# A change to a kernel

A Trainium2 kernel in raw Bass. Each change is traced through the code before it is run; then its result is given, and at the end why.

## The inputs

From the reference program:

~~~python
kernel_name = 'mk_conv_preact_d4_conv_nchw16_29c659'
~~~

The reference program's inputs, by name, type and shape:

~~~text
x: float32 [1, 16, 2048, 2048]
L0_conv_weights: float32 [15, 16, 16]
L0_conv_bias: float32 [15]
L1_conv_weights: float32 [15, 16, 16]
L1_conv_bias: float32 [15]
L2_conv_weights: float32 [15, 16, 16]
L2_conv_bias: float32 [15]
L3_conv_weights: float32 [15, 16, 16]
L3_conv_bias: float32 [15]
~~~

## The kernel

This version passes the check below. Parts that the changes do not touch are left out, as marked.

~~~python
import itertools
from contextlib import ExitStack
import numpy as np
import concourse.bass as bass
from concourse import mybir
LAYERS = 4
CH = 16
BLK = 128
PAIR = 2 * CH
SUB = 4
RANGE = 64
WROWS = 2
WIDE = PAIR * WROWS
COLS = BLK // WIDE
CHUNKS = RANGE // WROWS
REGIONS = CHUNKS // COLS
BANK_REGIONS = 4
MARKS = 2
DATA = PAIR * SUB
# ... lines 20 to 25 stand in the diff
ROWS = 6 * CH
FEATS = 5 * CH
EPS = 1e-5
U_, V_, E_, B_, P_, Q_ = (slice(CH * k, CH * k + CH) for k in range(6))
(D_DIA, D_GAM, D_TRACE, D_RHO, D_TOTAL, R_DIA, SWAP, R_GAM, SAME, S_DIA, S_GAM, ALL_TRACE, R_RHO, S_RHO,
 ALL_TOTAL) = range(15)
def quads(n):
    nb = n // BLK
    plain = {2 * J + e: [[(0, BLK, 2 * J + e, (J + k) % nb, False)] for k in range(1, nb // 2 + (J < nb // 2))]
             for J in range(nb) for e in range(2)}
    high, low = list(range(nb // 2)), list(range(nb // 2, nb))
    mixed = nb // 4
# ... lines 38 to 41 left out
    for J, K in couples:
        ranges = (2 * J, 2 * J + 1, 2 * K, 2 * K + 1)
        count = [len(plain[r]) for r in ranges]
# ... lines 45 to 52 left out
        for special, (r, use), (s, other) in ((tri[0], (2 * J, x), (2 * J + 1, 3 - x)),
                                              (rect, (2 * J, y), (2 * K + 1, 3 - y)),
                                              (tri[1], (2 * K, z), (2 * K + 1, 3 - z))):
# ... lines 56 to 75 left out
def lay_out(x):
# ... lines 77 to 81 left out
    row = np.arange(RANGE)[:, None]
    first_of = (0, DATA + MARKS * COLS)
    ranges = quad_ranges(n)
    for t, tile in enumerate(tiles):
        for lo, hi, r, J, half in tile:
            at = DATA + COLS * ranges[t // QUAD].index(r)
            v[t, lo:hi, :, at:at + COLS] = 1.0
            i, j = row + r * RANGE, J * BLK + np.arange(lo, hi)[None]
            for h, a in enumerate((x, xt)):
# ... lines 91 to 94 left out
                for e in range(2):
                    at = first_of[e] + h * CH * SUB
                    v[t, lo:hi, :, at:at + CH * SUB] = blk[:, :, e].reshape(hi - lo, RANGE // SUB // 2, CH * SUB)
    z = np.zeros((len(strips(n)), SUB, 2, CH, n), np.float32)
    for q, strip in enumerate(strips(n)):
        for at, g, j, width in strip:
            for h, a in enumerate((x, xt)):
                z[q, :, h, :, at:at + width] = a[:, SUB * g:SUB * g + SUB, j:j + width].transpose(1, 0, 2)
    v = v.reshape(len(tiles) // 2, 2, BLK, VW).transpose(0, 2, 1, 3)
    return np.ascontiguousarray(v).reshape(len(tiles) // 2, BLK, 2 * VW), *as_units(z.reshape(len(strips(n)), BLK, n))
def as_units(z):
    count, _, n = z.shape
    twos = z[:count - 1].reshape(count // 2, 2, BLK, n).transpose(0, 2, 1, 3)
    return np.ascontiguousarray(twos).reshape(count // 2, BLK, 2 * n), np.ascontiguousarray(z[count - 1, :, 0:n // 2])
def put_back(twos_out, half_out, diag_out, n):
    count = len(strips(n))
    o = np.zeros((count, BLK, n), np.float32)
    o[:count - 1] = twos_out.reshape(count // 2, BLK, 2, n).transpose(0, 2, 1, 3).reshape(count - 1, BLK, n)
    o[count - 1, :, 0:n // 2] = half_out
    o = o.reshape(count, SUB, 2, CH, n)
    upper = np.zeros((CH, n, n), np.float32)
    lower = np.zeros((CH, n, n), np.float32)
    for q, strip in enumerate(strips(n)):
        for at, g, j, width in strip:
            upper[:, SUB * g:SUB * g + SUB, j:j + width] = o[q, :, 0, :, at:at + width].transpose(1, 0, 2)
            lower[:, SUB * g:SUB * g + SUB, j:j + width] = o[q, :, 1, :, at:at + width].transpose(1, 0, 2)
    i = np.arange(n)
# ... lines 122 to 127 stand in the diff
    sub_of, half, chan_of = part // PAIR, part // CH % 2, part % CH
    v_half, v_chan = part % WIDE // (CH * WROWS), part // WROWS % CH
    v_sub = part % WROWS * COLS + part // WIDE
    sign = np.where(half == 0, 1., -1.)
    v_sign = np.where(v_half == 0, 1., -1.)
    r, o = np.arange(ROWS)[:, None], np.arange(ROWS)[None]
    same_group = (r % CH) // 2 == (o % CH) // 2
    energy = np.array([.5, .5, .5 / n, -.5 / n, .5, .5])
    centre = np.array([.5, 0, .5 / n, -.5 / n, 0, 0])
# ... lines 137 to 139 left out
    def gram_place(first, weight):
        m = np.zeros((BLK, FEATS))
        m[:, first:first + CH] = (v_chan[:, None] == np.arange(CH)) * -weight[:, None] / n
        return m
    def channel_spread(first, weight):
        m = np.zeros((FEATS, BLK))
        m[first:first + CH] = own_chan.T * weight / 2
        return m
# ... lines 148 to 153 stand in the diff
        "pair": ((v_half * CH + v_chan)[:, None] == np.arange(PAIR)) / n,
        "mean": np.full((BLK, BLK), 1. / n),
        "gram_p": gram_place(3 * CH, one),
        "gram_q": gram_place(4 * CH, v_sign),
        "dia_scale": np.broadcast_to(np.where(f < 4 * CH, 1., -1.) / (2. * n * n), (BLK, FEATS)),
        "blocks": blocks,
        "block_scale": blocks * np.where(f < 3 * CH, 1. / n, -.5 / n),
        "feat_scale": np.where(f < 3 * CH, 1., .5)[:, None],
# ... lines 162 to 164 left out
        "state": np.concatenate([eye(CH, FEATS), eye(CH, FEATS, CH), eye(CH, FEATS, 2 * CH), eye(CH, FEATS, 2 * CH),
                                 eye(CH, FEATS, 3 * CH), eye(CH, FEATS, 4 * CH)]),
        "state_t": np.concatenate([eye(CH, FEATS), eye(CH, FEATS, CH), eye(CH, FEATS, 2 * CH), eye(CH, FEATS, 2 * CH),
                                   eye(CH, FEATS, 3 * CH), eye(CH, FEATS, 4 * CH)]).T,
# ... lines 169 to 171 left out
    }
    where, at = {}, 0
    blob = np.zeros((BLK, sum(v.shape[1] for v in pieces.values())), np.float32)
    for name, v in pieces.items():
        blob[:v.shape[0], at:at + v.shape[1]] = v
# ... lines 177 to 183 stand in the diff
    sums = n // 2 // PAIR
    groups = n // SUB
    per_block = BLK // SUB
    tiles = pair_tiles(n)
    spans = quad_ranges(n)
    _, late_block, late_quads = quads(n)
# ... lines 190 to 193 left out
    order = [(u, k, q) for u, unit in enumerate(units) for k, q in enumerate(unit)]
# ... lines 195 to 198 left out
    with ctx:
        def sb(name, shape, dt=F32):
            return ctx.enter_context(nc.sbuf_tensor(name, shape, dt))
        def sem(name):
            return ctx.enter_context(nc.semaphore(name))
# ... lines 204 to 209 left out
        after = min(V_SLOTS * VW // n, 8) // 2
# ... lines 211 to 221 left out
        def stored(d, turn):
            return 16 * (turn if d >= BY_STRIP else turn - 1 + stores_of(d))
        def strip_buf(u, k):
            return home(u)[0] if units[u] == (half_strip,) else home(u)[0][:, k * n:(k + 1) * n]
        const = sb("const", [BLK, const_f32.shape[1]])
        col_sum = sb("col_sum", [BLK, nb, PAIR])
        row_sum = sb("row_sum", [BLK, groups])
        row_term = row_sum
        stage_buf = sb("stage", [BLK, max(2 * REGIONS * (WIDE + MARKS), n)])
        stage = stage_buf[:, 0:2 * REGIONS * (WIDE + MARKS)].rearrange("p (s m w) -> p s m w", s=2, m=REGIONS)
        col_term = stage_buf[:, 0:n]
        shared = sb("shared", [BLK, REGIONS * WIDE + nb * FEATS])
        gram_all = shared[:, 0:REGIONS * WIDE].rearrange("p (m w) -> p m w", m=REGIONS)
        f1 = shared[:, REGIONS * WIDE:].rearrange("p (b f) -> p b f", b=nb)
        f2 = shared[0:FEATS, REGIONS * WIDE + nb * FEATS - n:]
        dia_sb = shared[:, 0:quarter]
        gram = sb("gram", [BLK, WIDE])
# ... lines 239 to 246 stand in the diff
        state_t = sb("state_t", [FEATS, ROWS])
        mean_row = sb("mean_row", [1, ROWS])
        m80 = sb("m80", [1, 2, FEATS])
        m_col = sb("m_col", [FEATS, 1])
        normed = sb("normed", [97, FEATS + 1])
        feat_sum = sb("feat_sum", [BLK, 3 * CH])
        rs = sb("rs", [BLK, 2, FEATS])
        phi = sb("phi", [FEATS, FEATS])
        prod = sb("prod", [ROWS, FEATS])
        col = sb("col", [ROWS, 8])
        mixer = sb("mixer", [BLK, SUB, PAIR])
        coef = sb("coef", [FEATS, 5, CH])
        coef_t = sb("coef_t", [FEATS, SUB, PAIR])
        krow = sb("krow", [1, CH])
# ... lines 261 to 281 stand in the diff
            return half.rearrange("p b (m w) -> p b m w", m=BANK_REGIONS)
        late = slice(late_block * per_block, (late_block + 1) * per_block)
        dia_acc = ps[0:FEATS, 0, 512 - FEATS:512]
        def c(name):
            rows, at, width = where[name]
            return const[0:rows, at:at + width]
        ident, sub = c("ident"), c("sub")
        def chunk(s, k, marked):
            eight, odd = divmod(k // COLS, 2)
            at = DATA if odd and marked else DATA + MARKS * COLS if odd else 0
            wide = WIDE + MARKS if marked else WIDE
            first = s * VW + eight * EIGHT + at
            return early[:, first:first + wide * COLS].rearrange("p (e b) -> p e b", b=COLS)[:, :, k % COLS]
        def pairs_of(s):
            got = vbuf[:, s]
            return bass.AP(got.tensor, got.offset, [list(got.ap[0]), [SUB, PAIR], [EIGHT, RANGE // SUB // 2],
                                                    [DATA + MARKS * COLS, 2], [1, SUB]])
        v_in = [sem(f"v_in{s}") for s in range(V_SLOTS // 2)]
        z_in = [sem(f"z_in{s}") for s in range(TWOS + 1)]
        z_out = [sem(f"z_out{s}") for s in range(TWOS + 1)]
        const_in, dia_loaded, weights_in = sem("const_in"), sem("dia_loaded"), sem("weights_in")
        dia_scaled, dia_multiplied, dia_cov_done = sem("dia_scaled"), sem("dia_multiplied"), sem("dia_cov_done")
        gram_done, summed, sum_added = sem("gram_done"), sem("summed"), sem("sum_added")
# ... lines 305 to 311 stand in the diff
        terms_ready, col_term_done, row_term_done = sem("terms_ready"), sem("col_term_done"), sem("row_term_done")
        mixed, finished = sem("mixed"), sem("finished")
        half_mixed, half_finished = sem("half_mixed"), sem("half_finished")
        dia_ready, dia_taken, dia_out = sem("dia_ready"), sem("dia_taken"), sem("dia_out")
        block = ctx.enter_context(nc.Block())
        @block.sync
# ... lines 318 to 326 stand in the diff
                    sp.wait_ge(gram_done, t - V_SLOTS + 2)
                    sp.wait_ge(summed, t - V_SLOTS + 2)
# ... lines 329 to 337 stand in the diff
            sp.dma_start(half_buf, half).then_inc(z_in[TWOS], 16)
            sp.wait_ge(gram_done, len(tiles))
            sp.wait_ge(summed, len(tiles))
            for d in range(own_twos, TWOS):
                load(d)
            sp.wait_ge(from_pe, 1)
            load(own_twos - 1)
            for d in range(TWOS, half_strip // 2):
                sp.wait_ge(z_out[d % TWOS], stored(d % TWOS, d // TWOS))
                load(d)
            for s in range(TWOS):
                sp.wait_ge(z_out[s], stored(s, len(range(s, half_strip // 2, TWOS))))
            sp.wait_ge(z_out[TWOS], 16)
            sp.wait_ge(dia_out, 16 * 4)
        @block.gpsimd
        def _(pool):
            own = [0]
            def link(ins):
                own[0] += 1
                ins.then_inc(pool_own, 1)
                pool.wait_ge(pool_own, own[0])
            def add_quad(q):
                got = stage[:, q % 2].rearrange("p (m e) w -> p m e w", e=2)
                total = gram_all[:, :, 0:WIDE].rearrange("p (m e) w -> p m e w", e=2)
                pool.wait_ge(gram_staged, q + 1)
                if q:
                    pool.wait_ge(rows_added, q)
                for k, r in enumerate(spans[q]):
                    rows = row_sum[:, r * REGIONS:(r + 1) * REGIONS].rearrange("p (m e) -> p m e", e=2)
                    for e in range(2):
                        last = nc.gpsimd.tensor_tensor(rows[:, :, e], rows[:, :, e],
                                                       got[:, :, e, k if e else WIDE + k], ALU.add)
# ... lines 370 to 376 stand in the diff
                if q:
                    pool.wait_ge(gram_added, q)
                for e in range(2):
                    at = MARKS if e else 0
                    last = nc.gpsimd.tensor_tensor(total[:, :, e], total[:, :, e], got[:, :, e, at:at + WIDE], ALU.add)
                last.then_inc(gram_added, 1)
# ... lines 383 to 450 stand in the diff
                    pool.wait_ge(sum_added, t)
                blocks = list(dict.fromkeys(piece[3] for piece in tile))
                for J in blocks:
                    lo = min(piece[0] for piece in tile if piece[3] == J)
# ... lines 455 to 460 stand in the diff
            pool.wait_ge(gram_added, len(spans))
            left = REGIONS // 2
            while left:
                dst = gram_all[:, 0:left, 0:WIDE] if left > 1 else gram[:, :].unsqueeze(1)
                link(nc.gpsimd.tensor_tensor(dst, gram_all[:, 0:left, 0:WIDE], gram_all[:, left:2 * left, 0:WIDE], ALU.add))
                left //= 2
            g3 = gram[:, :].rearrange("p (c a) -> p c a", a=WROWS)
            link(nc.gpsimd.tensor_tensor(g3, g3, c("v_own").unsqueeze(1).to_broadcast([BLK, PAIR, WROWS]), ALU.mult))
            link(nc.gpsimd.tensor_tensor(gram_own[:, :], g3[:, :, 0], g3[:, :, 1], ALU.add))
            nc.gpsimd.tensor_tensor(rs[:, 0, 3 * CH:4 * CH], gram_own[:, 0:CH], gram_own[:, CH:], ALU.add)
            nc.gpsimd.tensor_tensor(rs[:, 1, 4 * CH:], gram_own[:, 0:CH], gram_own[:, CH:], ALU.subtract).then_inc(rs_done, 1)
            pool.wait_ge(to_pe, 1)
# ... lines 473 to 478 stand in the diff
                    act.wait_ge(gram_added, q - 1)
# ... lines 480 to 498 stand in the diff
                            last = nc.scalar.activation(spread[:, first:end, a], row_sum[:, first:end], ACT.Copy,
                                                        scale=c("v_sub")[:, a:a + 1])
                    last.then_inc(spread_early, 1)
            def root(layer):
                act.wait_ge(root_in, layer + 1)
                nc.scalar.activation(col[:, 4:5], col[:, 3:4], ACT.Sqrt).then_inc(root_out, 1)
            root(0)
            act.wait_ge(f2_ready, 1)
            for b in range(banks):
                last = nc.scalar.activation(f2[:, b * BANK:(b + 1) * BANK], ps[0:FEATS, 4 + b, 0:BANK], ACT.Copy,
                                            scale=c("feat_scale"))
            last.then_inc(f2_done, 1)
            for layer in range(1, LAYERS):
                root(layer)
            for b in range(banks):
                act.wait_ge(terms_ready, 2 + b)
                nc.scalar.activation(col_term[:, b * BANK:(b + 1) * BANK], ps[:, 4 + b, 0:BANK],
                                     ACT.Copy).then_inc(col_term_done, 1)
            for p, (u, k, q) in enumerate(order):
                buf, s, _ = home(u)
                if p == 0:
                    act.wait_ge(half_finished, 1)
                    act.dma_start(twos_out[0][:, 0:n // 2], buf[:, 0:n // 2]).then_inc(z_out[s], 16)
                    act.wait_ge(finished, 1)
                    act.dma_start(twos_out[0][:, n // 2:n], buf[:, n // 2:n]).then_inc(z_out[s], 16)
                elif u < BY_STRIP:
                    act.wait_ge(finished, p + 1)
                    act.dma_start(twos_out[u][:, k * n:(k + 1) * n], strip_buf(u, k)).then_inc(z_out[s], 16)
                elif k == len(units[u]) - 1:
                    act.wait_ge(finished, p + 1)
                    act.dma_start(half_out if s == TWOS else twos_out[units[u][0] // 2], buf).then_inc(z_out[s], 16)
                if q == half_strip:
                    act.wait_ge(dia_taken, 1)
                    for m in range(4):
                        act.dma_start(out_dia[m], dia_sb[32 * m:32 * m + CH, :]).then_inc(dia_out, 16)
        @block.vector
        def _(dve):
            own = [0]
            def link(ins):
                own[0] += 1
                ins.then_inc(dve_own, 1)
                dve.wait_ge(dve_own, own[0])
            tt = nc.vector.tensor_tensor
            for t in range(len(tiles)):
                s = t % V_SLOTS
                dve.wait_ge(v_in[s // 2], 16 * (t // V_SLOTS + 1))
                if t >= sums:
                    dve.wait_ge(sum_added, t - sums + 1)
# ... lines 547 to 576 stand in the diff
            nc.vector.scalar_tensor_tensor(f1[:, :, 0:CH], col_sum[:, :, CH:], 1.0 / n, by_row[:, :, 0:CH],
                                           ALU.mult, ALU.add)
            link(nc.vector.scalar_tensor_tensor(f1[:, :, CH:2 * CH], col_sum[:, :, 0:CH], 1.0 / n, by_row[:, :, CH:],
                                                ALU.mult, ALU.add))
            nc.vector.tensor_reduce(feat_sum[:, 0:2 * CH], f1[:, :, 0:2 * CH].rearrange("p b c -> p c b"), AX.X,
                                    ALU.add).then_inc(to_pe, 1)
# ... lines 583 to 585 left out
            link(tt(f1[:, :, 0:3 * CH], f1[:, :, 0:3 * CH], mean.unsqueeze(1).to_broadcast([BLK, nb, 3 * CH]),
                    ALU.subtract))
            tt(f1[:, :, 3 * CH:4 * CH], f1[:, :, 0:CH], f1[:, :, CH:2 * CH], ALU.add)
            tt(f1[:, :, 4 * CH:], f1[:, :, 0:CH], f1[:, :, CH:2 * CH], ALU.subtract).then_inc(to_pe, 1)
            for k in range(2):
                nc.vector.tensor_copy(mean_row[:, 2 * k * CH:2 * (k + 1) * CH].rearrange("p (r c) -> p r c", r=2),
                                      mean[0:1, 2 * k * CH:(2 * k + 1) * CH].unsqueeze(1).to_broadcast([1, 2, CH]))
            nc.vector.tensor_copy(m80[:, 0, 3 * CH:4 * CH], mean[0:1, 0:CH])
            nc.vector.tensor_scalar(m80[:, 1, 3 * CH:4 * CH], mean[0:1, 0:CH], 2.0 * n, None,
                                    ALU.mult).then_inc(to_pe, 1)
# ... lines 596 to 599 left out
            tt(phi[:, :], phi[:, :], dia_cov[:, :], ALU.add).then_inc(to_pe, 1)
            pe_in, pe_out = 4, 3
            for layer in range(LAYERS):
# ... lines 603 to 606 left out
                nc.vector.tensor_reduce(col[:, 2:3], prod[:, :], AX.X, ALU.add).then_inc(to_pe, 1)
                dve.wait_ge(from_pe, pe_out + 2)
                nc.vector.tensor_scalar(col[:, 3:4], ps[0:ROWS, 2, 0:1], EPS, None, ALU.add).then_inc(root_in, 1)
                dve.wait_ge(root_out, layer + 1)
# ... lines 611 to 616 left out
                tt(normed[0:ROWS, FEATS:], col[:, 0:1], col[:, 5:6], ALU.mult).then_inc(to_pe, 1)
# ... lines 618 to 620 left out
                tt(state_t[:, :], state_t[:, :], ps[0:FEATS, 0, 256:256 + ROWS], ALU.add).then_inc(to_pe, 1)
# ... lines 622 to 628 left out
            nc.vector.tensor_copy(coef_t[:, :, :], coef[:, 0:2].rearrange("f h c -> f (h c)").unsqueeze(1).to_broadcast(
                [FEATS, SUB, PAIR])).then_inc(to_pe, 1)
            dve.wait_ge(from_pe, pe_out + 1)
            link(tt(krow[:, :], mean_row[:, U_], ps[0:1, 2, 0:CH], ALU.subtract))
            nc.vector.tensor_copy(k_all.rearrange("z (r c) -> z r c", c=CH),
                                  krow[:, :].unsqueeze(1).to_broadcast([1, BLK // CH, CH])).then_inc(to_pe, 1)
            tt(mixer[:, :, :], ps[:, 0, 0:PAIR].unsqueeze(1).to_broadcast([BLK, SUB, PAIR]),
               sub.unsqueeze(2).to_broadcast([BLK, SUB, PAIR]), ALU.mult).then_inc(to_pe, 1)
            dve.wait_ge(terms_ready, 1)
            link(nc.vector.tensor_copy(k_col[:, :], ps[:, 2, 64:65]))
            nc.vector.tensor_scalar(row_term[:, :], ps[:, 3, 0:groups], k_col[:, :], None, ALU.add).then_inc(row_term_done, 1)
            dve.wait_ge(row_term_done, 1)
            dve.wait_ge(col_term_done, banks)
            for p, (u, k, q) in enumerate(order):
                buf, first = strip_buf(u, k), 4 * (p % 2)
                acc = ps[:, first:first + banks, 0:BANK]
                if p == 0:
                    dve.wait_ge(half_mixed, 1)
                    nc.vector.scalar_tensor_tensor(
                        buf[:, 0:n // 2].rearrange("p (b w) -> p b w", w=BANK), acc[:, 0:banks // 2], row_term[:, 0:1],
                        col_term[:, 0:n // 2].rearrange("p (b w) -> p b w", w=BANK), ALU.add,
                        ALU.add).then_inc(half_finished, 1)
                dve.wait_ge(mixed, p + 1)
                for at, g, j, width in todo[q] if p else [(n // 2, 0, n // 2, n // 2)]:
                    done = 0
                    while done < width:
                        b, off = divmod(at + done, BANK)
                        rest = width - done
                        if off == 0 and rest >= BANK:
                            wide = rest // BANK
                            ins = nc.vector.scalar_tensor_tensor(
# ... lines 660 to 664 left out
                        else:
                            piece = min(BANK - off, rest)
                            ins = nc.vector.scalar_tensor_tensor(
# ... lines 668 to 671 left out
                if q == half_strip:
                    dve.wait_ge(dia_ready, 1)
                    for m in range(4):
                        last = nc.vector.tensor_copy(dia_sb[32 * m:32 * m + CH, :],
                                                     ps[32 * m:32 * m + CH, first + 3, 0:quarter])
                    last.then_inc(dia_taken, 1)
        @block.tensor
        def _(pe):
            mm = nc.tensor.matmul
            def quad(parity, turn):
                for slot in range(QUAD * parity, QUAD * parity + QUAD):
                    opens, closes = slot % QUAD == 0, slot % QUAD == QUAD - 1
                    if slot % 2 == 0:
                        pe.wait_ge(v_in[slot // 2], 16 * (turn + 1))
                    for k in range(CHUNKS):
                        m, lane = k // COLS, k % COLS * WIDE
                        last = mm(regions(parity)[lane:lane + WIDE, m // BANK_REGIONS, m % BANK_REGIONS],
                                  chunk(slot, k, False), chunk(slot, k, True),
                                  start=opens and m % BANK_REGIONS == 0,
                                  stop=closes and m % BANK_REGIONS == BANK_REGIONS - 1)
# ... lines 692 to 712 stand in the diff
                    last = mm(ps[64 * h:64 * h + 64, 0, b * PAIR:(b + 1) * PAIR],
                              spread[:, first:first + per_block // 2].rearrange("p g a -> p (g a)"),
                              c("pair"), start=True, stop=True)
                return last
            one = ident[0:1, 0:1]
            pe.wait_ge(gram_staged, len(spans) - 1)
            pe.wait_ge(spread_early, 1)
# ... lines 720 to 732 stand in the diff
                mm(cov, f1[:, b], f1[:, b], start=b == 0, stop=False)
            pe.wait_ge(to_pe, 3)
            mm(ps[0:ROWS, 0, 0:1], mean_row[:, :], one, start=True, stop=True)
            mm(ps[0:FEATS, 0, 1:2], m80[:, 0], one, start=True, stop=True)
            mm(cov, m80[:, 1], m80[:, 0], start=False, stop=False)
# ... lines 738 to 760 stand in the diff
                        last = nc.tensor.transpose(ps[0:FEATS, 4 + b * BLK // BANK, b * BLK % BANK:b * BLK % BANK + BLK],
                                                   f1[:, b], ident)
                    last.then_inc(f2_ready, 1)
                pe.wait_ge(to_pe, pe_in + 2)
                mm(ps[0:ROWS, 3, 0:FEATS], step_m[0:ROWS, layer], normed[0:ROWS, 0:FEATS], start=True, stop=True)
                mm(ps[0:ROWS, 3, FEATS:FEATS + 1], step_mean[:, layer], normed[:, FEATS:], start=True, stop=True)
                mm(ps[0:1, 2, 256:256 + ROWS], normed[:, FEATS:], step_mean[:, layer], start=True, stop=True)
# ... lines 768 to 774 stand in the diff
            mm(ps[:, 0, 0:CH], c("spread_q"), state_t[:, Q_], start=False, stop=True)
            mm(ps[:, 0, CH:PAIR], c("spread_p"), state_t[:, P_], start=True, stop=False)
            mm(ps[:, 0, CH:PAIR], c("spread_nq"), state_t[:, Q_], start=False, stop=True).then_inc(from_pe, 1)
            pe.wait_ge(to_pe, pe_in + 1)
            by_sub = f2.rearrange("f (g a) -> f g a", a=SUB)
            for a in range(SUB):
                mm(ps[PAIR * a:PAIR * a + PAIR, 3, 0:groups], coef[:, 1:3].rearrange("f h c -> f (h c)"), by_sub[:, :, a],
                   start=True, stop=True)
            pe.wait_ge(to_pe, pe_in + 2)
            mm(ps[:, 2, 64:65], k_all, one, start=True, stop=True).then_inc(terms_ready, 1)
            for b in range(banks):
                mm(ps[:, 4 + b, 0:BANK], coef_t[:, :, :].rearrange("f a m -> f (a m)"), f2[:, b * BANK:(b + 1) * BANK],
                   start=True, stop=True).then_inc(terms_ready, 1)
            pe.wait_ge(to_pe, pe_in + 3)
            for p, (u, k, q) in enumerate(order):
                buf, first = strip_buf(u, k), 4 * (p % 2)
                _, s, turn = home(u)
                width = sum(s_[3] for s_ in todo[q])
# ... lines 793 to 800 left out
                pe.wait_ge(z_in[s], 16 * (turn + 1))
# ... lines 802 to 808 left out
                if q == half_strip:
                    pe.wait_ge(ones_done, 1)
                    for m in range(4):
                        dst = ps[32 * m:32 * m + CH, first + 3, 0:quarter]
                        mm(dst, state_t[:, E_], f2[:, m * quarter:(m + 1) * quarter], start=True, stop=False)
                        last = mm(dst, mean_row[:, E_], ones[:, 0:quarter], start=False, stop=True)
                    last.then_inc(dia_ready, 1)
def kernel(x, **inputs):
# ... lines 817 to 820 left out
    def dram(name, a):
        arrays[name] = a
        aps[name] = nc.dram_tensor(name, a.shape, mybir.dt.from_np(a.dtype), kind="ExternalInput").ap()
        return aps[name]
    x = np.asarray(x)
    n = x.shape[2]
    nb = n // BLK
# ... lines 828 to 847 stand in the diff
~~~

## The check

Each version is built for the chip and then run in the instruction-level simulator with its race detector on. The run must end, and the outputs must be finite and agree with the reference within bounds. A version can fail by a data race, a semaphore race, a deadlock, NaN or inf, wrong values, a read of memory that it has not written, or a refusal by the build. The simulator fills memory that was never written with NaN and refuses most reads of bytes that still belong to an earlier tile.

## Change 1, to the kernel above

~~~diff
--- before.py
+++ after.py
@@ -20,6 +20,8 @@
 EIGHT = 2 * DATA + MARKS * COLS
 VW = RANGE // SUB // 2 * EIGHT
 QUAD = 4
+DIA_TURN = 3
+PLACE_FROM = 8
 HALF_AT = 16
 BY_STRIP = 2
 V_SLOTS = 2 * QUAD
@@ -122,6 +124,50 @@
     res = np.where((i[:, None] > i[None])[None], lower.transpose(0, 2, 1), upper)
     res[:, i, i] = diag_out.transpose(1, 0, 2).reshape(CH, n)
     return res[None]
+def matrix_terms(n):
+    U, V, E, B, P, Q = range(6)
+    step = np.zeros((6, 6, 15))
+    for row, rho, s, d, on_u, on_v in ((U, R_RHO, S_RHO, D_RHO, SAME, SWAP), (V, R_GAM, S_GAM, D_GAM, SWAP, SAME)):
+        step[row, U, [rho, on_u]] += 1
+        step[row, V, [s, on_v]] += 1
+        step[row, B, [rho, s]] += 1
+        step[row, E, [rho, s, d]] += 1
+    step[E, U, [R_RHO, R_GAM]] += 1 / n
+    step[E, V, [S_RHO, S_GAM]] += 1 / n
+    step[E, U, R_DIA] += 1
+    step[E, V, S_DIA] += 1
+    step[E, B] += step[E, U] + step[E, V]
+    step[E, E] += step[E, B]
+    step[E, E, [D_RHO, D_GAM]] += 1 / n
+    step[E, E, [D_DIA, SAME, SWAP]] += 1
+    step[B, U, [R_RHO, R_GAM]] -= 1 / n
+    step[B, V, [S_RHO, S_GAM]] -= 1 / n
+    step[B, B] += step[B, U] + step[B, V]
+    step[B, E] += step[B, B]
+    step[B, E, [D_RHO, D_GAM]] -= 1 / n
+    step[B, B, [SAME, SWAP]] += 1
+    step[P, P, [SAME, SWAP]] += 1
+    step[Q, Q, SAME] += 1
+    step[Q, Q, SWAP] -= 1
+    more = np.zeros((6, 6, 15))
+    for row, rho, s in ((U, R_RHO, S_RHO), (V, R_GAM, S_GAM), (E, R_DIA, S_DIA)):
+        more[row, U, s] += 1
+        more[row, V, rho] += 1
+    for o in (U, V, E, B):
+        more[U, o, ALL_TOTAL] += 1
+        more[E, o, ALL_TRACE] += 1
+        more[E, o, ALL_TOTAL] += 1 / n
+        more[B, o, ALL_TOTAL] -= 1 / n
+    more[U, E, D_TOTAL] += 1
+    more[E, E, D_TRACE] += 1
+    more[E, E, D_TOTAL] += 1 / n
+    more[B, E, D_TOTAL] -= 1 / n
+    for row, by in ((E, 1 / n), (B, -1 / n)):
+        more[row, U, [S_RHO, S_GAM]] += by
+        more[row, V, [R_RHO, R_GAM]] += by
+    def listed(a):
+        return [(o, k, a[:, o, k]) for o in range(6) for k in range(15) if a[:, o, k].any()]
+    return listed(step), listed(more)
 def constants(n):
     eye = np.eye
     part = np.arange(BLK)
@@ -148,6 +194,7 @@
     one = np.ones(BLK)
     pieces = {
         "ident": eye(BLK),
+        "terms": np.repeat(np.array([by for part in matrix_terms(n) for _, _, by in part]).T, CH, axis=0),
         "sub": (sub_of[:, None] == np.arange(SUB)).astype(np.float64),
         "v_sub": (v_sub[:, None] == np.arange(SUB)).astype(np.float64),
         "v_own": (part[:, None] % WROWS == np.arange(WROWS)).astype(np.float64),
@@ -177,7 +224,7 @@
         where[name] = (v.shape[0], at, v.shape[1])
         at += v.shape[1]
     return blob, where
-def build(nc, n, v, twos, half, dia, dia_pair, weights, biases, const_f32, twos_out, half_out, out_dia, where):
+def build(nc, n, v, twos, half, dia, weights, biases, const_f32, twos_out, half_out, out_dia, where):
     F32 = mybir.dt.float32
     ALU, ACT, AX = mybir.AluOpType, mybir.ActivationFunctionType, mybir.AxisListType
     nb = n // BLK
@@ -239,8 +286,8 @@
         gram_own = sb("gram_own", [BLK, PAIR])
         dia_in = sb("dia_in", [BLK, nb, CH])
         dia_cov = sb("dia_cov", [FEATS, FEATS])
-        bias_sb = sb("bias_sb", [1, LAYERS, 15])
-        beta = sb("beta", [1, LAYERS])
+        bias_sb = sb("bias_sb", [97, LAYERS, 15])
+        beta = sb("beta", [97, LAYERS])
         step_m = sb("step_m", [97, LAYERS, ROWS])
         step_mean = sb("step_mean", [97, LAYERS, ROWS])
         state = sb("state", [ROWS, FEATS + 1])
@@ -261,21 +308,15 @@
         k_all = rs[0:1, :, :].rearrange("p r f -> p (r f)")[:, 0:BLK]
         k_col = sb("k_col", [BLK, 1])
         ones = col_sum[0:1, :, :].rearrange("p b c -> p (b c)")
-        wsize = LAYERS * 6 * ROWS
-        place_size = 2 * wsize + 4 * LAYERS * CH
-        early_size = place_size + LAYERS * 15 * CH + 2 * nb * FEATS + LAYERS * ROWS
-        early_slots = -(-(early_size + sums * PAIR) // n)
+        early_size = LAYERS * 16 * CH + 2 * nb * FEATS
+        early_slots = -(-(early_size + n // 2 + sums * PAIR) // n)
         early_use = ring_own[:, Z_OWN - early_slots:, :].rearrange("p s w -> p (s w)")
         part_sum = ring_own[:, Z_OWN - 1, n // 2:n // 2 + sums * PAIR].rearrange("p (s c) -> p s c", c=PAIR)
-        place_buf = early_use[0:CH, 0:place_size]
-        at = place_size + LAYERS * 15 * CH
-        wt = early_use[0:CH, place_size:at].rearrange("p (l k o) -> p l k o", l=LAYERS, k=15)
+        at = LAYERS * 15 * CH
+        wt = early_use[0:ROWS, 0:at].rearrange("p (k l o) -> p k l o", l=LAYERS, k=15)
         dia2 = early_use[:, at:at + nb * FEATS].rearrange("p (b f) -> p b f", f=FEATS)
         dia2s = early_use[:, at + nb * FEATS:at + 2 * nb * FEATS].rearrange("p (b f) -> p b f", f=FEATS)
-        brow = early_use[0:1, at + 2 * nb * FEATS:early_size].rearrange("p (l r) -> p l r", l=LAYERS)
-        place = [place_buf[:, m * wsize:(m + 1) * wsize].rearrange("p (l r o) -> p l r o", l=LAYERS, r=6)
-                 for m in range(2)]
-        wtmp = place_buf[:, 2 * wsize:place_size].rearrange("p (k l o) -> p k l o", k=4, l=LAYERS)
+        part_w = early_use[0:ROWS, at + 2 * nb * FEATS:at + 2 * nb * FEATS + LAYERS * CH].rearrange("p (l o) -> p l o", l=LAYERS)
         ps = ctx.enter_context(nc.psum_tensor("ps", [BLK, 8, 512], F32))
         def regions(q):
             half = ps[:, q % 2 * 4:q % 2 * 4 + 4, 0:BANK_REGIONS * (WIDE + MARKS)]
@@ -305,7 +346,9 @@
         gram_staged, gram_added, rows_added = sem("gram_staged"), sem("gram_added"), sem("rows_added")
         spread_early, spread_late = sem("spread_early"), sem("spread_late")
         rs_done, ones_done = sem("rs_done"), sem("ones_done")
-        place_done, matrices_in, beta_done = sem("place_done"), sem("matrices_in"), sem("beta_done")
+        matrices_in, biases_in = sem("matrices_in"), sem("biases_in")
+        mean_cleared = sem("mean_cleared")
+        dia_cleared, dia_built = sem("dia_cleared"), sem("dia_built")
         pool_own, dve_own = sem("pool_own"), sem("dve_own")
         to_pe, from_pe = sem("to_pe"), sem("from_pe")
         f2_ready, f2_done, root_in, root_out = sem("f2_ready"), sem("f2_done"), sem("root_in"), sem("root_out")
@@ -318,9 +361,6 @@
         def _(sp):
             def load(d):
                 sp.dma_start(two_buf[d % TWOS], twos[d]).then_inc(z_in[d % TWOS], 16)
-            for layer in range(LAYERS):
-                sp.dma_start(wt[:, layer], weights[layer].rearrange("k c o -> c k o")).then_inc(weights_in, 16)
-                sp.dma_start(bias_sb[:, layer], biases[layer].rearrange("(z k) -> z k", z=1)).then_inc(weights_in, 16)
             for t in range(0, len(tiles), 2):
                 s = t % V_SLOTS
                 if t >= V_SLOTS:
@@ -329,9 +369,8 @@
                 sp.dma_start(early[:, s * VW:(s + 2) * VW], v[t // 2]).then_inc(v_in[s // 2], 16)
                 if t == V_SLOTS - 2:
                     sp.dma_start(const[:, :], const_f32).then_inc(const_in, 16)
-                    sp.dma_start(dia2[:, :, :], dia_pair).then_inc(dia_loaded, 16)
                     sp.dma_start(dia_in[:, :, :], dia).then_inc(dia_loaded, 16)
-            sp.wait_ge(matrices_in, 16 * 13)
+            sp.wait_ge(matrices_in, 1)
             sp.wait_ge(dia_cov_done, 1)
             for d in range(own_twos - 1):
                 load(d)
@@ -370,7 +409,7 @@
                 last.then_inc(rows_added, 1)
                 if q == len(spans) - 1:
                     pool.wait_ge(rows_added, len(spans))
-                    pool.wait_ge(matrices_in, 16 * 13)
+                    pool.wait_ge(matrices_in, 1)
                     nc.gpsimd.tensor_tensor(spread[:, late], row_sum[:, late].unsqueeze(2).to_broadcast([BLK, per_block, SUB]),
                                             c("v_sub").unsqueeze(1).to_broadcast([BLK, per_block, SUB]),
                                             ALU.mult).then_inc(spread_late, 1)
@@ -383,68 +422,33 @@
             link(nc.gpsimd.memset(gram_all[:, :, :], 0.0))
             link(nc.gpsimd.memset(col_sum[:, :, :], 0.0))
             link(nc.gpsimd.memset(row_sum[:, :], 0.0))
-            pool.wait_ge(weights_in, 16 * 2 * LAYERS)
-            coefs, mean_coefs = place
-            def w(k):
-                return wt[:, :, k, :]
-            def put(dst, a, b, op=ALU.add):
-                link(nc.gpsimd.tensor_tensor(dst, a, b, op))
-            def neg(dst, a):
-                link(nc.gpsimd.tensor_scalar(dst, a, -1.0, None, ALU.mult))
-            link(nc.gpsimd.memset(coefs, 0.0))
-            link(nc.gpsimd.memset(mean_coefs, 0.0))
-            UR, VR, ER, BR, PR, QR = range(6)
-            for rb, (r, s_, d, on_u, on_v) in ((UR, (R_RHO, S_RHO, D_RHO, SAME, SWAP)),
-                                               (VR, (R_GAM, S_GAM, D_GAM, SWAP, SAME))):
-                put(coefs[:, :, rb, U_], w(r), w(on_u))
-                put(coefs[:, :, rb, V_], w(s_), w(on_v))
-                put(coefs[:, :, rb, B_], w(r), w(s_))
-                put(coefs[:, :, rb, E_], coefs[:, :, rb, B_], w(d))
-            tr, ts, td, tk = (wtmp[:, k] for k in range(4))
-            for tmp, a, b in ((tr, R_RHO, R_GAM), (ts, S_RHO, S_GAM), (td, D_RHO, D_GAM)):
-                put(tmp, w(a), w(b))
-            link(nc.gpsimd.tensor_scalar(wtmp[:, 0:3], wtmp[:, 0:3], 1.0 / n, None, ALU.mult))
-            link(nc.gpsimd.tensor_scalar(tk, w(ALL_TOTAL), 1.0 / n, None, ALU.mult))
-            eb = coefs[:, :, ER]
-            bb = coefs[:, :, BR]
-            put(eb[:, :, U_], w(R_DIA), tr)
-            put(eb[:, :, V_], w(S_DIA), ts)
-            put(eb[:, :, B_], eb[:, :, U_], eb[:, :, V_])
-            put(eb[:, :, E_], eb[:, :, B_], w(D_DIA))
-            put(eb[:, :, E_], eb[:, :, E_], td)
-            put(coefs[:, :, PR, P_], w(SAME), w(SWAP))
-            put(coefs[:, :, QR, Q_], w(SAME), w(SWAP), ALU.subtract)
-            both = coefs[:, :, PR, P_]
-            put(eb[:, :, E_], eb[:, :, E_], both)
-            neg(bb[:, :, U_], tr)
-            neg(bb[:, :, V_], ts)
-            put(bb[:, :, E_], bb[:, :, U_], bb[:, :, V_])
-            put(bb[:, :, B_], bb[:, :, E_], both)
-            put(bb[:, :, E_], bb[:, :, E_], td, ALU.subtract)
-            link(nc.gpsimd.tensor_copy(mean_coefs, coefs))
-            mb = mean_coefs
-            def more(rb, cols, a, op=ALU.add):
-                put(mb[:, :, rb, cols], mb[:, :, rb, cols], a, op)
-            for rb, r, s_ in ((UR, R_RHO, S_RHO), (VR, R_GAM, S_GAM), (ER, R_DIA, S_DIA)):
-                more(rb, U_, w(s_))
-                more(rb, V_, w(r))
-            for cols in (U_, V_, E_, B_):
-                more(UR, cols, w(ALL_TOTAL))
-                more(ER, cols, w(ALL_TRACE))
-                more(ER, cols, tk)
-                more(BR, cols, tk, ALU.subtract)
-            more(UR, E_, w(D_TOTAL))
-            more(ER, E_, w(D_TRACE))
-            more(ER, U_, ts)
-            more(ER, V_, tr)
-            more(BR, U_, ts, ALU.subtract)
-            more(BR, V_, tr, ALU.subtract)
-            link(nc.gpsimd.tensor_scalar(td, w(D_TOTAL), 1.0 / n, None, ALU.mult))
-            more(ER, E_, td)
-            own[0] += 1
-            nc.gpsimd.tensor_tensor(mb[:, :, BR, E_], mb[:, :, BR, E_], td, ALU.subtract).then_inc(pool_own, 1)
-            pool.wait_ge(pool_own, own[0])
-            nc.gpsimd.memset(col[:, 7:8], 0.0).then_inc(place_done, 1)
+            nc.gpsimd.memset(dia2[:, :, :], 0.0).then_inc(dia_cleared, 1)
+            pool.wait_ge(dia_cleared, 1)
+            def matrices():
+                step_terms, more_terms = matrix_terms(n)
+                by = c("terms")
+                pool.wait_ge(weights_in, 16)
+                pool.wait_ge(const_in, 16)
+                pool.wait_ge(mean_cleared, 1)
+                link(nc.gpsimd.memset(step_m[0:ROWS], 0.0))
+                yield
+                for i, (o, k, _) in enumerate(step_terms):
+                    dst = step_m[0:ROWS, :, o * CH:(o + 1) * CH]
+                    link(nc.gpsimd.tensor_scalar(part_w, wt[:, k], by[:, i:i + 1], None, ALU.mult))
+                    link(nc.gpsimd.tensor_tensor(dst, dst, part_w, ALU.add))
+                    if i % 2:
+                        yield
+                link(nc.gpsimd.tensor_copy(step_mean[0:ROWS], step_m[0:ROWS]))
+                yield
+                for i, (o, k, _) in enumerate(more_terms):
+                    j = len(step_terms) + i
+                    dst = step_mean[0:ROWS, :, o * CH:(o + 1) * CH]
+                    link(nc.gpsimd.tensor_scalar(part_w, wt[:, k], by[:, j:j + 1], None, ALU.mult))
+                    link(nc.gpsimd.tensor_tensor(dst, dst, part_w, ALU.add))
+                    if i % 2:
+                        yield
+                nc.gpsimd.drain().then_inc(matrices_in, 1)
+            between = matrices()
             for t, tile in enumerate(tiles):
                 pool.wait_ge(summed, t + 1)
                 if t:
@@ -455,6 +459,9 @@
                     hi = max(piece[1] for piece in tile if piece[3] == J)
                     last = nc.gpsimd.tensor_tensor(col_sum[lo:hi, J], col_sum[lo:hi, J], part_sum[lo:hi, t % sums], ALU.add)
                 last.then_inc(sum_added, 1)
+                if t >= PLACE_FROM:
+                    pool.wait_ge(sum_added, t + 1)
+                    next(between, None)
                 if t % QUAD == 1 and t > QUAD:
                     add_quad(t // QUAD - 1)
             add_quad(len(spans) - 1)
@@ -473,6 +480,8 @@
             nc.gpsimd.memset(ones, 1.0).then_inc(ones_done, 1)
         @block.scalar
         def _(act):
+            act.dma_start(wt[:, :, :, :].rearrange("p k l o -> p (k l o)"), weights).then_inc(weights_in, 16)
+            act.dma_start(bias_sb[96:97, :, :].rearrange("p l k -> p (l k)"), biases).then_inc(biases_in, 16)
             for q in range(len(spans)):
                 act.wait_ge(gram_done, QUAD * (q + 1))
                 if q >= 2:
@@ -480,19 +489,16 @@
                 nc.scalar.activation(stage[:, q % 2].rearrange("p (b m) w -> p b m w", m=BANK_REGIONS),
                                      regions(q), ACT.Copy).then_inc(gram_staged, 1)
                 if q == 1:
+                    act.wait_ge(dia_loaded, 16)
+                    act.wait_ge(dia_cleared, 1)
+                    for first in (3 * CH, 4 * CH):
+                        nc.scalar.activation(dia2[:, :, first:first + CH], dia_in[:, :, :], ACT.Copy).then_inc(dia_built, 1)
+                if q == DIA_TURN * 2 - 1:
                     act.wait_ge(dia_multiplied, 1)
                     nc.scalar.activation(dia_cov[:, :], dia_acc, ACT.Copy).then_inc(dia_cov_done, 1)
-                if q == 5:
-                    act.wait_ge(place_done, 1)
-                if 5 <= q < 17:
-                    m, rb = divmod(q - 5, 6)
-                    dst = (step_m, step_mean)[m]
-                    act.dma_start(dst[rb * CH:(rb + 1) * CH], place[m][:, :, rb, :]).then_inc(matrices_in, 16)
-                if q == 17:
-                    act.wait_ge(beta_done, 1)
-                    act.dma_start(step_mean[96:97], brow[:, :, :]).then_inc(matrices_in, 16)
-                if q == max(len(spans) - 2, 17):
-                    act.wait_ge(matrices_in, 16 * 13)
+                if q == len(spans) - 2:
+                    act.wait_ge(const_in, 16)
+                    act.wait_ge(matrices_in, 1)
                     act.wait_ge(rows_added, len(spans) - late_quads)
                     for a in range(SUB):
                         for first, end in [p for p in ((0, late.start), (late.stop, groups)) if p[0] < p[1]]:
@@ -547,30 +553,33 @@
                 nc.vector.tensor_reduce(
                     part_sum[:, t % sums],
                     pairs_of(s), AX.XYZ, ALU.add).then_inc(summed, 1)
-                if t == 4:
+                if t == 12:
                     dve.wait_ge(const_in, 16)
-                    dve.wait_ge(dia_loaded, 32)
+                    dve.wait_ge(dia_loaded, 16)
+                    dve.wait_ge(dia_built, 2)
                     tt(dia2s[:, :, :], dia2[:, :, :], c("dia_scale").unsqueeze(1).to_broadcast([BLK, nb, FEATS]),
                        ALU.mult).then_inc(dia_scaled, 1)
                     nc.vector.tensor_copy(f1[:, :, 2 * CH:3 * CH], dia_in[:, :, :])
                     nc.vector.tensor_reduce(feat_sum[:, 2 * CH:], dia_in[:, :, :].rearrange("p b c -> p c b"), AX.X, ALU.add)
                     nc.vector.tensor_copy(state[:, 0:FEATS], c("state"))
                     link(nc.vector.tensor_copy(state_t[:, :], c("state_t")))
-                if t == 8:
-                    dve.wait_ge(weights_in, 16 * 2 * LAYERS)
-                    link(nc.vector.tensor_reduce(beta[:, :], bias_sb[:, :, :], AX.X, ALU.add))
-                    link(nc.vector.memset(brow[:, :, :], 0.0))
-                    nc.vector.tensor_copy(brow[:, :, 0:4 * CH],
-                                          beta[:, :].unsqueeze(2).to_broadcast([1, LAYERS, 4 * CH])).then_inc(beta_done, 1)
+                if t == 1:
+                    nc.vector.memset(step_mean[96:97], 0.0).then_inc(mean_cleared, 1)
+                if t == 16:
+                    dve.wait_ge(biases_in, 16)
+                    dve.wait_ge(mean_cleared, 1)
+                    link(nc.vector.tensor_reduce(beta[96:97], bias_sb[96:97], AX.X, ALU.add))
+                    nc.vector.tensor_copy(step_mean[96:97, :, 0:4 * CH],
+                                          beta[96:97].unsqueeze(2).to_broadcast([1, LAYERS, 4 * CH]))
                     link(nc.vector.memset(rs[:, :, :], 0.0))
                     link(nc.vector.memset(normed[:, :], 0.0))
                     nc.vector.memset(normed[96:97, FEATS:FEATS + 1], 1.0)
                     nc.vector.memset(m80[:, :, :], 0.0)
                     link(nc.vector.memset(mean_row[:, :], 0.0))
-                if t == 12:
+                if t == 8 * DIA_TURN:
                     dve.wait_ge(dia_cov_done, 1)
                     link(tt(dia_cov[:, :], dia_cov[:, :], c("blocks"), ALU.mult))
-            dve.wait_ge(matrices_in, 16 * 13)
+            dve.wait_ge(matrices_in, 1)
             dve.wait_ge(sum_added, len(tiles))
             dve.wait_ge(from_pe, 1)
             by_row = ps[:, 0, 0:nb * PAIR].rearrange("p (b c) -> p b c", c=PAIR)
@@ -692,21 +701,24 @@
                     last.then_inc(gram_done, 1)
             quad(0, 0)
             quad(1, 0)
-            pe.wait_ge(gram_staged, 1)
+            def turns(first, end):
+                with pe.Fori(first, end) as turn:
+                    pe.wait_ge(gram_staged, 2 * turn - 1)
+                    quad(0, turn)
+                    pe.wait_ge(gram_staged, 2 * turn)
+                    quad(1, turn)
+            turns(1, DIA_TURN)
+            pe.wait_ge(gram_staged, 2 * DIA_TURN - 1)
             pe.wait_ge(dia_scaled, 1)
             for b in range(nb):
                 last = mm(dia_acc, dia2s[:, b], dia2[:, b], start=b == 0, stop=b == nb - 1)
             last.then_inc(dia_multiplied, 1)
             pe.wait_ge(dia_cov_done, 1)
-            with pe.Fori(1, len(spans) // 2) as turn:
-                pe.wait_ge(gram_staged, 2 * turn - 1)
-                quad(0, turn)
-                pe.wait_ge(gram_staged, 2 * turn)
-                quad(1, turn)
-            moving = const[:, 0:256].bitcast(mybir.dt.bfloat16)
-            def spin(count, bank):
+            turns(DIA_TURN, len(spans) // 2)
+            moving = const[:, 0:192].bitcast(mybir.dt.bfloat16)
+            def spin(count):
                 for _ in range(count):
-                    mm(ps[:, bank, 0:512], moving[:, 0:BLK], moving, start=True, stop=True)
+                    mm(ps[:, 1, BLK:512], moving[:, 0:BLK], moving, start=True, stop=True)
             def by_rows(b):
                 for h in range(2):
                     first = b * per_block + h * per_block // 2
@@ -720,13 +732,13 @@
             for b in range(nb):
                 if b != late_block:
                     by_rows(b)
-            spin(3, 1)
+            spin(4)
             pe.wait_ge(spread_late, 1)
             by_rows(late_block).then_inc(from_pe, 1)
-            spin(6, 1)
+            spin(11)
             pe.wait_ge(to_pe, 1)
             mm(ps[:, 2, 0:3 * CH], c("mean"), feat_sum[:, :], start=True, stop=True).then_inc(from_pe, 1)
-            spin(9, 1)
+            spin(14)
             pe.wait_ge(to_pe, 2)
             cov = ps[0:FEATS, 3, 0:FEATS]
             for b in range(nb):
@@ -738,23 +750,22 @@
             pe.wait_ge(rs_done, 1)
             mm(cov, c("gram_p"), rs[:, 0], start=False, stop=False)
             mm(cov, c("gram_q"), rs[:, 1], start=False, stop=True).then_inc(from_pe, 1)
-            spin(3, 1)
+            spin(6)
             pe_in = 4
             for layer in range(LAYERS):
-                if layer > 1:
-                    spin(3, 7)
+                if layer:
+                    spin(4)
                 pe.wait_ge(to_pe, pe_in)
                 mm(ps[0:ROWS, 0, 0:1], c("centre"), state[:, FEATS:], start=True, stop=True)
                 mm(ps[0:ROWS, 1, 0:FEATS], state_t[:, :], phi[:, :], start=True, stop=True).then_inc(from_pe, 1)
                 if layer == 1:
                     pe.wait_ge(f2_done, 1)
-                if layer:
-                    spin(3, 7)
+                spin(5)
                 pe.wait_ge(to_pe, pe_in + 1)
                 mm(ps[0:ROWS, 2, 0:1], c("energy"), col[:, 2:3], start=True, stop=False)
                 mm(ps[0:ROWS, 2, 0:1], c("energy_mean"), col[:, 1:2], start=False, stop=True).then_inc(from_pe, 1)
                 if layer:
-                    spin(9, 7)
+                    spin(13)
                 else:
                     pe.wait_ge(gram_staged, len(spans))
                     for b in range(nb):
@@ -768,7 +779,7 @@
                 mm(ps[0:FEATS, 0, 256:256 + ROWS], normed[0:ROWS, 0:FEATS], step_m[0:ROWS, layer],
                    start=True, stop=True).then_inc(from_pe, 1)
                 pe_in += 3
-            spin(3, 7)
+            spin(4)
             pe.wait_ge(to_pe, pe_in)
             mm(ps[0:1, 2, 0:CH], m_col[:, :], state_t[:, P_], start=True, stop=True)
             mm(ps[:, 0, 0:CH], c("spread_p"), state_t[:, P_], start=True, stop=False)
@@ -828,20 +839,18 @@
     blob, where = constants(n)
     pairs, twos_in, half_in = lay_out(x)
     on_diagonal = x[0][:, np.arange(n), np.arange(n)].reshape(CH, nb, BLK).transpose(2, 1, 0)
-    twice = np.zeros((BLK, nb, FEATS), np.float32)
-    twice[:, :, 3 * CH:4 * CH] = on_diagonal
-    twice[:, :, 4 * CH:] = on_diagonal
     v = dram("pairs", pairs)
     twos = dram("strip_in", twos_in)
     half = dram("half_in", half_in)
     dia = dram("dia", np.ascontiguousarray(on_diagonal))
-    dia_pair = dram("dia_pair", twice)
-    ws = [dram(f"weights{k}", np.ascontiguousarray(inputs[f"L{k}_conv_weights"])) for k in range(LAYERS)]
-    bs = [dram(f"bias{k}", np.ascontiguousarray(inputs[f"L{k}_conv_bias"])) for k in range(LAYERS)]
+    by_layer = np.stack([np.asarray(inputs[f"L{k}_conv_weights"]) for k in range(LAYERS)])
+    by_channel = by_layer.transpose(2, 1, 0, 3).reshape(CH, 15 * LAYERS * CH)
+    ws = dram("weights", np.ascontiguousarray(np.tile(by_channel, (6, 1))))
+    bs = dram("biases", np.concatenate([np.asarray(inputs[f"L{k}_conv_bias"]) for k in range(LAYERS)])[None])
     cf = dram("const_f32", blob)
     twos_out = nc.dram_tensor("out", twos_in.shape, mybir.dt.float32, kind="ExternalOutput").ap()
     half_out = nc.dram_tensor("half_out", half_in.shape, mybir.dt.float32, kind="ExternalOutput").ap()
     out_dia = nc.dram_tensor("out_dia", (4, CH, n // 4), mybir.dt.float32, kind="ExternalOutput").ap()
-    build(nc, n, v, twos, half, dia, dia_pair, ws, bs, cf, twos_out, half_out, out_dia, where)
+    build(nc, n, v, twos, half, dia, ws, bs, cf, twos_out, half_out, out_dia, where)
     r = run_bass_kernel_spmd(nc, [arrays], core_ids=[0])
     return put_back(*(np.asarray(r.results[0][k]) for k in ("out", "half_out", "out_dia")), n)
~~~

### Trace

1. Hunks in order.
 - Constants `DIA_TURN = 3` and `PLACE_FROM = 8`.
 - `matrix_terms` lists (column, k, six row factors). `constants` gains "terms", second in the blob.
 - `build` loses `dia_pair`. `bias_sb` and `beta` grow to 97 partitions.
 - The early layout is redrawn: `wt` on 96 partitions, `dia2`, `dia2s`, `part_w`.
 - Semaphores: `place_done` and `beta_done` go; `biases_in`, `mean_cleared`, `dia_cleared`, `dia_built` come; `matrices_in` counts to 1.
 - SP drops the weight and pair loads.
 - Pool builds the matrices from a generator between tiles.
 - ACT loads weights and biases and fills `dia2`.
 - DVE moves its side work to t = 1, 12, 16, 24.
 - PE splits its loop at turn 3. `spin` now writes `ps[:, 1, BLK:512]`, with new counts and places.
 - The host stacks weights and biases.

2. Does the early layout overlap? `f2` is filled from banks 4 to 7 at 512 columns each, so n = 2048 and nb = 16 fit the code. `wt` is 15·4·16 = 960 columns, `dia2` is 960:2240, `dia2s` 2240:3520, `part_w` 3520:3584. `early_slots` = ceil((3584+1024+1024)/2048) = 3. `part_sum` starts at n//2 of the last slot, 2·2048+1024 = 5120 in `early_use`. 3584 is below 5120, so nothing overlaps.

3. May a strip load overwrite these bytes while in use? SP waits `matrices_in` 1 and `dia_cov_done` 1 before the first loads, and `from_pe` 1 before `load(own_twos - 1)`. `matrices_in` comes from `nc.gpsimd.drain()` after the last `link` has waited for its own instruction, so `wt` and `part_w` are spent. `dia_cov_done` follows `dia_multiplied`, the last PE read of `dia2` and `dia2s`. The two waits close it.

4. Who writes `dia2` before it is read? Pool's memset increments `dia_cleared`; ACT waits for it and for `dia_loaded` 16, then does two copies into columns 48:64 and 64:80, each incrementing `dia_built`. DVE waits `dia_built` 2 at t = 12, and PE follows `dia_scaled`. The weight DMA covers only columns 0:960, disjoint from the memset. Closed.

5. Are the matrices the same? Row U: U gets R_RHO+SAME, V gets S_RHO+SWAP, B gets R_RHO+S_RHO, E adds D_RHO, as before. Row E: E column = B + D_DIA + (D_RHO+D_GAM)/n + SAME + SWAP. Row B: E is copied from B before SAME and SWAP are added, then loses the D terms. P gets the sum, Q the difference. The additional mean terms match the removed `more` calls one by one. The tiled weights put channel c on partition 16·row + c, and "terms" repeats each factor 16 times, so scalar and operand agree. Values are preserved.

6. Does the generator finish? Step terms by column: U 5, V 5, E 11, B 8, P 2, Q 2 = 33; more terms: U 5, V 5, E 4, B 2 = 16. It needs one next for the memset, 16 for the step pairs, one for the copy, 8 for the more pairs and one for the drain, 27 in all. From t = 8 that ends near t = 34; the old code handled at least 18 spans, or 72 tiles. The generator's own waits are weights, constants and `mean_cleared` from DVE's t = 1. No loss there.

7. Can the moved waits deadlock?
 - ACT at q = 1 needs `dia_in`, which SP issues at t = 6; DVE at t = 12 needs only that.
 - PE runs turns 1 and 2, quads 2 to 5, then waits `gram_staged` 5 and `dia_scaled`.
 - ACT at q = 4 needs `gram_added` 3, which Pool gives at t = 13; at q = 5 it needs `gram_added` 4, at t = 17. Neither needs DVE past t = 24.
 - ACT then waits `dia_multiplied`, DVE at t = 24 waits `dia_cov_done`, and PE waits it before quad 6. The order is acyclic.
 - `dia_acc` is in bank 0 after quad 4 was staged, while quad 5 uses banks 4 to 7. No conflict there.

8. Row 96 of `step_mean`: DVE zeroes it at t = 1, waits `mean_cleared`, links the reduction into `beta[96:97]`, then writes 64 columns. The operands start at partition 96. Pool writes only rows 0:96. PE's read follows `to_pe`, and DVE waited `matrices_in` first. Closed.

9. Is the `spin` operand finite and legal? `const[:, 0:192]` as bf16 is 384 columns, matching 512-128. It covers the identity and terms; multiples of 1/2048 have short mantissas, so their low halves give no infinity pattern. Legal.

10. Who else uses bank 1 while `spin` runs? Before the layers the printed reads are of other banks: `by_row` in bank 0, `mean` in bank 2. Within a layer: `mm(ps[0:ROWS, 1, 0:FEATS], state_t[:, :], phi[:, :], ...).then_inc(from_pe, 1)`, then, for layer 0 at once, `spin(5)`, then `pe.wait_ge(to_pe, pe_in + 1)`. The consumer of that product is DVE, which forms `prod` and ends with `tensor_reduce(col[:, 2:3], prod[:, :], ...).then_inc(to_pe, 1)`. The lines writing `prod` are left out, but the product has no other printed consumer, and this increment is what PE next awaits. So the DVE read of bank 1 falls between `from_pe` and `to_pe`, exactly where five matmuls write all four quadrants of bank 1.

11. Do disjoint columns close it? Bytes 0:80 and 128:512 do not overlap, so values and the start flag do no harm: no group is open in bank 1, and the flag clears bits, not data. But the Trainium skill's PSUM page says a TensorE write and a VectorE access in one bank and quadrant collide even at disjoint columns, and hardware does not arbitrate. No semaphore separates `spin(5)` from that read. The removed code used bank 7 here and skipped layer 0.

12. Other spins: `spin(13)` starts after `to_pe` shows `prod` consumed; DVE then reads bank 2. `spin(4)` at a layer's head overlaps DVE work on banks 0, 2 and 3. `spin(6)` precedes any product in bank 1. These close.

13. Weighing: layout, matrices, waits and loops hold. The one fault met is `spin(5)` in bank 1 against the unordered DVE read of the same bank, first in layer 0 and again in each layer. The check counts a bank conflict as a race. What remains uncertain is the unprinted read and whether disjoint columns in one bank are flagged. The forecast is a data race, with a pass possible if only bytes are compared.

Verdict before the run: it fails with a data race (chance of passing: 45 in 100).

### Result

The version failed with a data race.

~~~text
PsumBankConflict: PSUM bank conflict (core 0): DVE READ(ps) and the earlier PE WRITE(ps) both use PSUM bank 1, partitions 0-31, and nothing orders them: the earlier instruction is PE instruction #8560 and engine DVE is only synchronized with PE instructions through #8555.
Prior Instruction I-6048 :  PE Matmult out=[dt.float32@ps_set+640:[[4096, 128], [1, 384]]] in=[dt.bfloat16@const_set:[[3192, 128], [1, 384]], dt.bfloat16@const_set:[[3192, 128], [1, 128]]] start_tensor_calc=True stop_tensor_calc=True tile_size=(128, 128) tile_position=(0, 0) 
Current Instruction I-3830 : DVE TensorTensor wait:S[dve_own]>=11 out=[dt.float32@prod_set:[[80, 96], [1, 80]]] in=[dt.float32@state_set:[[81, 96], [1, 80]], dt.float32@ps_set+512:[[4096, 96], [1, 80]]] op=AluOpType.mult  update:S[dve_own]++1
~~~

## Trying a fix

Steps 10 and 11 found this. Element 512 of `ps` is the product in bank 1, read for `prod`; element 640 is column 128, where `spin(5)` writes. Bank 7 gives a repair for every layer, once `gram_staged` and later `f2_done` free it.

~~~diff
--- before.py
+++ after.py
@@ -717,7 +717,7 @@
             turns(DIA_TURN, len(spans) // 2)
             moving = const[:, 0:192].bitcast(mybir.dt.bfloat16)
-            def spin(count):
+            def spin(count, bank=1):
                 for _ in range(count):
-                    mm(ps[:, 1, BLK:512], moving[:, 0:BLK], moving, start=True, stop=True)
+                    mm(ps[:, bank, BLK:512], moving[:, 0:BLK], moving, start=True, stop=True)
             def by_rows(b):
                 for h in range(2):
@@ -761,5 +761,7 @@
                 if layer == 1:
                     pe.wait_ge(f2_done, 1)
-                spin(5)
+                if not layer:
+                    pe.wait_ge(gram_staged, len(spans))
+                spin(5, 7)
                 pe.wait_ge(to_pe, pe_in + 1)
                 mm(ps[0:ROWS, 2, 0:1], c("energy"), col[:, 2:3], start=True, stop=False)
@@ -768,5 +770,4 @@
                     spin(13)
                 else:
-                    pe.wait_ge(gram_staged, len(spans))
                     for b in range(nb):
                         last = nc.tensor.transpose(ps[0:FEATS, 4 + b * BLK // BANK, b * BLK % BANK:b * BLK % BANK + BLK],
~~~

`spin(5, 7)` leaves bank 1 to the DVE read. In layer 0 the moved wait puts ACT's last staging read of bank 7 first; in layer 1 `f2_done` does so for ACT's feature copies. ACT's staging does not depend on a layer, so the wait cannot deadlock. The other spins fall outside the read of the product. A later fault, hidden until now, or a left-out read of bank 1 remains the risk. Chance of passing: 86 in 100.

The patched version passed the check.

The run confirms that with `spin(5, 7)` no bank conflict is reported anywhere and the outputs agree; the patched version was not run on a chip. It cures the fault: the filler leaves the bank that DVE reads, and `spin` stays in every layer. It gives up only bank 1 at this one place. The moved wait was not tested alone; `rs_done` already follows the last staging, so it adds no order there.

## Why change 1 failed

The deciding rule, from the Trainium skill's PSUM page, is that two engines are kept apart in PSUM by bank and quadrant, so disjoint columns do not help. Before the change, the filler at this place ran in bank 7, and only under `if layer:`, after `f2_done` at layer 1. A chip is exposed too: the page reports `PSUM_COLLISION`, with wrong data for colliding readers.

The trace in hindsight. Steps 10 and 11 decided it, with the right cause. Step 10 rested on left-out lines for the read of the product, and the message confirms that read. The result also settles step 13's doubt: disjoint columns in one bank are flagged.

Step 9's "It covers the identity and terms" is short: 128 + 49 = 177 columns, and 192 also take in "sub", "v_sub", "v_own" and five columns of "pair". Those hold 0, 1 or 1/n, so its conclusion stands. Step 2's n = 2048 was an inference. Step 7's "DVE at t = 12 needs only that" is false: DVE there also waits for `const_in` and for `dia_built` 2, which ACT gives after Pool's `dia_cleared`. The order is acyclic all the same. The "Bytes 0:80 and 128:512" of step 11 are fp32 columns, not bytes. The pass of the patched version showed no second fault behind the first.

To carry over. When filler matmuls are added or moved to another PSUM bank, list for each placement which other engine can be reading or writing that bank with no wait that puts its access before the filler or after it. Count bank and quadrant rather than columns.
